# A change to a kernel

A Trainium2 kernel in raw Bass. Each change is traced through the code before it is run; then its result is given, and at the end why.

## The inputs

The reference program's inputs, by name, type and shape:

~~~text
x: float32 [3125, 128]
src: int32 [50000]
dst: int32 [50000]
edge_type_64: int32 [50000]
edge_weight1: float32 [50000, 1]
L0_gnn_W_in: float32 [128, 64]
L0_gnn_b_in: float32 [64]
L0_gnn_W_out: float32 [64, 128]
L0_gnn_b_out: float32 [128]
L1_gnn_weight: float32 [16, 128, 128]
L1_gnn_w_comp: float32 [64, 16]
L1_gnn_h_bias: float32 [128]
L1_gnn_loop_weight: float32 [128, 128]
~~~

## The kernel

This version passes the check below. Parts that the changes do not touch are left out, as marked.

~~~python
import itertools
from contextlib import ExitStack
import numpy as np
import concourse.bass as bass
from concourse import mybir
F32 = mybir.dt.float32
BF16 = mybir.dt.bfloat16
I32 = mybir.dt.int32
I16 = mybir.dt.int16
U16 = mybir.dt.uint16
ALU = mybir.AluOpType
ACT = mybir.ActivationFunctionType
AX = mybir.AxisListType
ds = bass.ds
P = 128
N = 3125
E = 50000
FEAT = 128
HID = 64
BASES = 16
TYPES = 64
# ... lines 22 to 25 left out
NT = -(-E // P)
TAIL = E - (NT - 1) * P
TC = -(-NT // P)
WIN = 16
WPG = P // WIN
STAGES = WPG // 2
NW = NG * WPG
HI = P // WIN
LO = NPAD // HI
S = NT + NW - 1
U = 10
TURNS = S // U
HALF = S // 2
RING = 4
IOTA_BANK = 7
IDLE_MM = 12
H_FROM = 4
TAIL_H = 22
ROWS = S // 2 + TURNS + NW + 1 + NT
CRING = 6
COEF_BANK = 6
SIXTH, SIXTH_SHIFT = 10923, 16
FREE_SHIFT, FREE_MASK = 12, 0xFF
LAST_SHIFT = 20
ROW = 2
# ... lines 51 to 59 stand in the diff
BANK_BITS = 3
GRING = 64
GSTEP = 4
BATCH = 5
STARTS = (0, 5, 10, 15, 19, 23, NG)
NB = len(STARTS) - 1
# ... lines 66 to 78 stand in the diff
OUT_PARTS = tuple((max(g - 4, 3), g) for g in range(NG, 3, -4)) + ((0, 3),)
# ... lines 80 to 85 stand in the diff
        self.made = 0
    def register(self):
        self.made += 1
        return self.engine.alloc_register(f"{self.name}{self.made}")
    def alu(self, a, b, op):
        out = self.register()
        self.engine.reg_alu(out, a, b, op)
        return out
    def new_word(self):
        self.word, self.left = self.register(), U - 1
        return self.word
    def first(self):
# ... lines 98 to 107 left out
        return self.total, self.engine.snap(self.total, donate=True, min_val=1, max_val=self.top)
    def place(self, total, ring):
        return self.engine.snap(self.alu(total, ring - 1, ALU.bitwise_and), donate=True, min_val=0, max_val=ring - 1)
def tiles_view(flat, c0, c1):
    return flat[c0 * P * P:c1 * P * P].rearrange("(c t e) -> t c e", t=P, e=P)
def build(nc, x, src, dst, etype, norm, W_in, b_in, W_out, b_out, weight, w_comp, h_bias, loop_w, out):
    assert TURNS * U == S
    ctx = ExitStack()
    with ctx:
        def sb(name, shape, dt):
# ... lines 118 to 124 stand in the diff
        h2_dram = nc.dram_tensor("h2_dram", (NPAD, FEAT), F32, kind="Internal").ap()
        CT = sb("CT", [P, NG, NPAD], BF16)
        u0 = sb("u0", [P, NG, PART], BF16)
        ohbuf = sb("ohbuf", [P, U * (P + LO)], BF16)
        acc = sb("acc", [P, NG, HID], F32)
        stage = sb("stage", [P, WPG, LO], BF16)
        keys = sb("keys", [P, 2 * S], F32)
        key2, loP = keys[:, 0:S].bitcast(I16), keys[:, S:2 * S]
        tab_count = sb("tab_count", [1, TURNS, ROW], I32)
        tab_end = sb("tab_end", [1, NW // 2], I32)
        dlP = sb("dlP", [P, S], F32)
        src_col = sb("src_col", [P, NT], I32)
# ... lines 137 to 143 left out
        norm_col = sb("norm_col", [P, NT + 1], F32)
        wc_sb = sb("wc_sb", [P, 2, BASES], F32)
        wc_parts = sb("wc_parts", [P, PARTS, 2, BASES], BF16)
        wc_rest = sb("wc_rest", [P, 2, BASES], F32)
        coef_out = sb("coef_out", [P, HALVES, CCH * BASES], F32)
        tab_sum = sb("tab_sum", [1, TURNS, 2], I32)
        tab_pair = sb("tab_pair", [1, TURNS], I32)
        tab_back = sb("tab_back", [1, NW // 2], I32)
        tab_tile = sb("tab_tile", [1, NT], U16)
        weights = sb("weights", [1, 2, U], F32)
        rings = u0[:, :, :].rearrange("p g k -> p (g k)")
        half = HU * (P + LO)
        halves = [ohbuf[:, 0:half], ohbuf[:, half:2 * half], rings[:, 0:half]]
# ... lines 157 to 163 stand in the diff
        x2b, h2b = between[:, 0:2], between[:, 2:4]
        at = [0]
        def carve_keys(n):
            at[0] += n
            assert at[0] <= 2 * S
            return keys[:, at[0] - n:at[0]]
        fT = carve_keys((BATCH + 1) // 2 * P)
        wout2 = carve_keys(2 * FEAT).rearrange("p (h f) -> p h f", h=2)
        bout = carve_keys(FEAT)
        stats2 = carve_keys(NG * 6).rearrange("p (g k) -> p g k", g=NG)
        mv2 = carve_keys(NG * 2).rearrange("p (g k) -> p g k", g=NG)
        late = CT[:, :, :].rearrange("p g n -> p (g n)").bitcast(F32)
        at = [0]
        def carve(n):
            at[0] += n
            assert at[0] <= late.shape[1]
            return late[:, at[0] - n:at[0]]
# ... lines 181 to 197 left out
        words = carve(TURNS * 2)
# ... lines 199 to 209 left out
        at[0] = TAIL_H * NPAD // 2
# ... lines 211 to 215 left out
        def rows_at(flat):
            ws, ts = flat[:, 0:S // 2].bitcast(I16), flat[:, S // 2:S // 2 + TURNS]
            ends = flat[:, S // 2 + TURNS:S // 2 + TURNS + NW + 1]
            return ws, ts, ends, flat[:, ROWS - NT:ROWS]
        rows = carve(ROWS)
        ws_s, ts_last, end_f, tile_f = rows_at(rows)
        after = CT[:, :, :].rearrange("p g n -> p (g n)").bitcast(F32)
        at2 = [0]
        def carve2(n):
            at2[0] += n
            assert at2[0] <= after.shape[1]
            return after[:, at2[0] - n:at2[0]]
        gring = carve2(GRING * FEAT).rearrange("p (r f) -> p r f", r=GRING)
        coef_flat = carve2(NT * BASES)
        coef = coef_flat.rearrange("p (t b) -> p t b", b=BASES)
        wrel = carve2(BASES * FEAT).rearrange("p (b o) -> p b o", b=BASES)
# ... lines 232 to 238 left out
        kpair = carve2(U * WIN * BASES).rearrange("p (u b d) -> p u b d", u=U, b=BASES)
        zsb = carve2(2 * P * BASES).rearrange("p (h b d) -> p h b d", h=2, b=BASES)
        at[0] = 0
        rows2 = carve_keys(ROWS)
        ws_r, ts_r, ends_r, tile_r = rows_at(rows2)
        bits = carve_keys(TURNS)
        ws_last = carve_keys(TURNS)
# ... lines 246 to 248 left out
        def carve_stage(n):
            at3[0] += n
            assert at3[0] <= stage_f.shape[1]
            return stage_f[:, at3[0] - n:at3[0]]
        ws_f = carve_stage(S)
        turn_i = carve_stage(TURNS + 1).bitcast(I32)
        turn_f = carve_stage(TURNS + 1)
        grp_f = carve_stage(TURNS + 1)
        begun = carve_stage(TURNS + 1)
# ... lines 258 to 283 left out
        cols_made = sem("cols_made")
        sums_read = sem("sums_read")
        counts_made = sem("counts_made")
        pool_t = sem("pool_t")
        parts_made = sem("parts_made")
        rel_tables = sem("rel_tables")
        rows_st = sem("rows_st")
        rows_in = sem("rows_in")
        slots_free = sem("slots_free")
        oh_ready = sem("oh_ready")
# ... lines 294 to 300 stand in the diff
        coef_st = [sem(f"coef_st{b}") for b in range(HALVES)]
        passed = sem("passed")
        deg_done = sem("deg_done")
        deg_cut = sem("deg_cut")
        u_ready = sem("u_ready")
        prop_done = sem("prop_done")
        prop_read = sem("prop_read")
        out_zero = sem("out_zero")
        ld_out = sem("ld_out")
# ... lines 310 to 343 left out
        def _(sp):
            sp.wait_ge(pool_c, 6)
            full = TC - 1
            rest = NT - 1 - full * P
            def load_rows(row, flat, signal):
                sp.dma_start(row[:, 0:full, :], tiles_view(flat, 0, full)).then_inc(signal, 16)
                sp.dma_start(row[0:rest, full, :],
                             flat[full * P * P:(NT - 1) * P].rearrange("(t e) -> t e", e=P)).then_inc(signal, 16)
                sp.dma_start(row[rest:rest + 1, full, 0:TAIL],
                             flat[(NT - 1) * P:E].rearrange("(t e) -> t e", t=1)).then_inc(signal, 16)
# ... lines 354 to 360 left out
            sp.dma_start(bin_sb[:], b_in.unsqueeze(0).broadcast_to([P, HID])).then_inc(ld_par, 16)
# ... lines 362 to 364 left out
            sp.dma_start(tiles_view(types_dram, 0, TC), type_b).then_inc(types_st, 16)
            sp.wait_ge(slots_listed, 1)
            sp.wait_ge(cols_made, 1)
            sp.dma_start(rows_dram, rows[0:1, :]).then_inc(rows_st, 16)
            sp.addr_align(BLOCK, offset=0, max_nops=0)
            def rows_out(first, last):
                with sp.Fori(first, last) as g:
                    for j in range(WPG):
                        if j % 2 == 0:
                            sp.wait_ge(staged, g * STAGES + (j // 2 + 1))
                        sp.dma_start(CT[WIN * j:WIN * (j + 1), ds(g, 1), :].rearrange("d a (h l) -> d (a h) l", h=HI),
                                     stage[:, j, :]).then_inc(ct_in[j // 2], 16)
            rows_out(0, TAIL_H)
            sp.wait_ge(hadded, H_TURNS)
            sp.wait_ge(rows_st, 16)
            rows_out(TAIL_H, NG)
# ... lines 381 to 386 left out
            sp.dma_start(bout, b_out.unsqueeze(0).broadcast_to([P, FEAT])).then_inc(ld_out, 16)
# ... lines 388 to 393 left out
                    sp.dma_start(x2b[:, b % 2, 0:SIZES[b] - 1, :],
                                 x[STARTS[b] * P:(NG - 1) * P].rearrange("(g p) f -> p g f", p=P)).then_inc(x_in[b % 2], 16)
                    sp.dma_start(x2b[0:N - (NG - 1) * P, b % 2, SIZES[b] - 1, :], x[(NG - 1) * P:N]).then_inc(x_in[b % 2], 16)
            load_x(0)
            load_x(1)
            for b in range(NB):
                if b == NB - 2:
                    sp.wait_ge(prop_done, LAYERS * NG)
                    sp.dma_start(wrel[:], weight.rearrange("b i o -> i b o")).then_inc(ld_two, 16)
# ... lines 403 to 409 stand in the diff
                sp.dma_start(batch_rows(x2_dram, b), x2b[:, b % 2, 0:SIZES[b]]).then_inc(x2_st[b % 2], 16)
                sp.wait_ge(h2_made, STARTS[b + 1])
                sp.dma_start(batch_rows(h2_dram, b), h2b[:, b % 2, 0:SIZES[b]]).then_inc(h2_st[b % 2], 16)
                if b + 2 < NB:
                    sp.wait_ge(x2_st[b % 2], 16 * (b // 2 + 1))
                    load_x(b + 2)
            sp.dma_start(coef[:, 0:NT - U, :].rearrange("p t b -> p (t b)"),
                         coef_dram[:, 0:(NT - U) * BASES]).then_inc(ld_coefs, 16)
            for b in range(2):
# ... lines 419 to 423 left out
            sp.addr_align(BLOCK, offset=0, max_nops=0)
            with sp.Fori(0, NT // GRING) as k:
# ... lines 426 to 428 left out
            for i in range(NT % GRING):
                sp.wait_ge(g_in[i], 16 * (NT // GRING + 1))
                sp.sem_inc(gathered, 1)
            for i, (lo, hi) in enumerate(OUT_PARTS):
                sp.wait_ge(out_ready, i + 1)
                whole = min(hi, N // P)
                sp.dma_start(out[lo * P:whole * P].rearrange("(g p) f -> p g f", p=P), h2[:, lo:whole, :]).then_inc(ost, 16)
# ... lines 436 to 439 left out
        def _(pool):
# ... lines 441 to 445 left out
            pool.memset(wc_sb[:], 0.0).then_inc(pool_c, 1)
            pool.iota(iota_i[:], pattern=[[1, S]], base=0, channel_multiplier=0).then_inc(pool_c, 1)
            pool.iota(tidx_i[:], pattern=[[P, TC]], base=0, channel_multiplier=1).then_inc(pool_c, 1)
            pool.memset(ident[:], 0.0).then_inc(pool_c, 1)
            pool.wait_ge(pool_c, 9)
            pool.affine_select(out=ident[:], in_=ident[:], compare_op=ALU.not_equal, fill=1.0, base=0,
                               pattern=[[-1, P]], channel_multiplier=1).then_inc(pool_c, 1)
            pool.memset(ones_bf[:], 1.0).then_inc(pool_c, 1)
            pool.memset(zeros[:], 0.0).then_inc(pool_c, 1)
# ... lines 455 to 485 stand in the diff
                ins.then_inc(pool_t, 1)
                if wait:
                    pool.wait_ge(pool_t, tabled[0])
            turn = lambda row: row[0:1, :].rearrange("p (c u) -> p c u", u=U)
            before = lambda hi: ends_r[0:1, 0:NW].rearrange("p (w k) -> p w k", k=2)[:, :, hi]
            pool.wait_ge(rows_in, 16)
            step_t(pool.iota(turn_i[0:1, :], pattern=[[U, TURNS + 1]], base=-1, channel_multiplier=0), False)
            step_t(pool.memset(grp_f[0:1, :], 0.0), False)
            step_t(pool.tensor_copy(ws_f[0:1, :], ws_r[0:1, :]))
            step_t(pool.tensor_copy(turn_f[0:1, :], turn_i[0:1, :]), False)
            step_t(pool.tensor_copy(ws_last[0:1, :], turn(ws_f)[:, :, U - 1]))
            step_t(pool.tensor_tensor(turn(ws_f), turn(ws_f), weights[:, 1].unsqueeze(1).broadcast_to([1, TURNS, U]), ALU.mult))
# ... lines 498 to 503 left out
            step_t(pool.tensor_scalar(tab_pair[:], bits[0:1, :], -1.0, float(NT + ((1 << U - 1) - 1 << BASE)),
# ... lines 505 to 509 left out
            for g in range(NG):
                step_t(pool.tensor_scalar(begun[0:1, :], turn_f[0:1, :], ends_r[0:1, g * WPG:g * WPG + 1], None, ALU.is_le))
                step_t(pool.tensor_tensor(grp_f[0:1, :], grp_f[0:1, :], begun[0:1, :], ALU.add))
            step_t(pool.tensor_scalar(begun[0:1, :], grp_f[0:1, :], 32.0, None, ALU.mult))
            step_t(pool.tensor_tensor(begun[0:1, 0:TURNS], begun[0:1, 0:TURNS], grp_f[0:1, 1:TURNS + 1], ALU.add))
            step_t(pool.tensor_copy(tab_sum[:, :, 1], begun[0:1, 0:TURNS]), False)
# ... lines 516 to 520 left out
            for b in range(NB):
                pool.wait_ge(x_in[b % 2], 16 * (b // 2 + 1) + (16 if b == NB - 1 else 0))
                rows = x2b[:, b % 2, 0:SIZES[b]]
                pool.tensor_tensor(rows, rows, bout.unsqueeze(1).broadcast_to([P, SIZES[b], FEAT]),
# ... lines 525 to 527 left out
            pool.wait_ge(cols_made, 2)
            place = pool.alloc_register("tile_place")
            def gather(j):
                tile = NT - 1 - j
# ... lines 532 to 536 left out
            for first in range(GRING, NT, GSTEP):
                last = min(first + GSTEP, NT) - 1
                freed = NT - 1 - (last - GRING)
                pool.load(place, tab_tile[0:1, freed:freed + 1])
                pool.wait_ge(pair_in, pool.snap(place, min_val=1, max_val=2 * S))
                pool.sem_inc(passed, 1)
                for j in range(first, last + 1):
                    gather(j)
        @block.vector
        def _(dve):
# ... lines 547 to 593 left out
            halves_of = lambda row: row[0:1, :].rearrange("p (n k) -> p n k", k=HU)
# ... lines 595 to 597 left out
            step(dve.scalar_tensor_tensor(bank_s[0:1, :], sixth_i[0:1, :], float(-CRING), ws_s[0:1, :], ALU.mult, ALU.add))
            step(dve.tensor_tensor(turn(banked), turn(bank_s), weights[:, 0].unsqueeze(1).broadcast_to([1, TURNS, U]),
                                   ALU.mult))
            step(dve.tensor_reduce(words[0:1, :], halves_of(banked), AX.X, ALU.add))
            step(dve.scalar_tensor_tensor(words[0:1, :], halves_of(ws_s)[:, :, HU - 1], float(1 << FREE_SHIFT), words[0:1, :],
                                          ALU.mult, ALU.add))
            step(dve.tensor_single_scalar(tab_count[:, :, 0:2], words[0:1, :].rearrange("p (c i) -> p c i", i=2),
                                          float(CRING << FREE_SHIFT), ALU.add), False)
# ... lines 606 to 609 left out
            twice = lambda rows: rows.unsqueeze(2).broadcast_to([P, HALF, 2])
# ... lines 611 to 621 left out
            def split_parts():
                dve.wait_ge(ld_par, 64)
                step(dve.tensor_copy(wc_parts[:, 0], wc_sb[:]))
                step(dve.tensor_tensor(wc_rest[:], wc_sb[:], wc_parts[:, 0], ALU.subtract))
                step(dve.tensor_copy(wc_parts[:, 1], wc_rest[:]))
                step(dve.tensor_tensor(wc_parts[:, 2], wc_rest[:], wc_parts[:, 1], ALU.subtract))
                dve.sem_inc(parts_made, 1)
            def make_means():
                dve.wait_ge(stats_made, 1)
                step(dve.tensor_single_scalar(less_mean, row_sums, -1.0 / FEAT, ALU.mult))
                dve.sem_inc(norm_made, 1)
            def make_scales():
                dve.wait_ge(stats_made, 2)
                step(dve.tensor_scalar(squares, squares, 1.0 / FEAT, EPS, ALU.mult, ALU.add))
                dve.sem_inc(norm_made, 1)
                dve.wait_ge(act_c, 1)
# ... lines 638 to 656 stand in the diff
                    col = slice(s, s + 1) if isinstance(s, int) else ds(s, 1)
                    if u % HU == 0:
                        if not isinstance(s, int) or s >= HALVES * HU:
                            dve.wait_ge(pairs_done, c * U + (u - (HALVES - 1) * HU))
                        cols = slice(s, s + HU) if isinstance(s, int) else ds(s, HU)
                        dve.tensor_tensor(ohA[h][:].rearrange("p u (k e) -> p u k e", e=2),
                                          iota16[:, 0:P].rearrange("p (k e) -> p k e", e=2).unsqueeze(1)
                                          .broadcast_to([P, HU, P // 2, 2]),
# ... lines 665 to 677 stand in the diff
                dve.tensor_copy(hT[:, 0:n * P], ps[:, 7, 0:n * P]).then_inc(hcopied, 1)
            def add_bias(q):
                n = min(4, NG - 4 * q)
                dve.wait_ge(hmul, q + 1)
# ... lines 682 to 717 stand in the diff
            dve.sem_inc(deg_cut, 1)
            step(dve.tensor_scalar(small[:, 3, :], deg, 0.0, None, ALU.is_gt), False)
            dve.wait_ge(act_c, 2 + NG)
            step(dve.reciprocal(small[:, 4, :], small[:, 4, :]))
            step(dve.tensor_tensor(dis[:], small[:, 4, :], small[:, 3, :], ALU.mult))
            def scaled(k, b):
                return v_tmp[:, k, 0:SIZES[b]], dis[:, STARTS[b]:STARTS[b + 1]].unsqueeze(2).broadcast_to([P, SIZES[b], HID])
            def thirds(u, b):
                rows = u[:, STARTS[b]:STARTS[b + 1], :].rearrange("p g (k h) -> p g k h", k=3)
# ... lines 727 to 736 left out
            def between_blocks(b):
# ... lines 738 to 747 left out
                gs = slice(STARTS[b], STARTS[b + 1])
# ... lines 749 to 781 left out
            pairs = Turn(dve, "pair", NT)
            def operands(c, first=False, nodes=ps[:, IOTA_BANK, 0:WIN], between=None):
                row = slice(TURNS - 1 - c, TURNS - c) if isinstance(c, int) else ds(c * -1 + (TURNS - 1), 1)
                dve.load(pairs.new_word(), tab_pair[0:1, row])
                counts = [pairs.first()]
                for u in range(U):
                    if u % 2 == 0:
# ... lines 789 to 792 left out
                        if not first:
                            dve.wait_ge(pairs2, c * U + (u + 2 - U))
                    total, tiles = counts[u]
                    back = U - 1 - u
                    dve.tensor_copy(gpair[:, u:u + 1, :], gring[:, ds(pairs.place(total, GRING), 1), :]).then_inc(pair_in, 1)
                    dl = dlP[:, back:S - U + back + 1]
                    dl = dl[:, S - U - c * U:S - U - c * U + 1] if isinstance(c, int) else dl[:, ds(c * -U + (S - U), 1)]
                    dve.scalar_tensor_tensor(kpair[:, u, :, :], nodes.unsqueeze(1).broadcast_to([P, BASES, WIN]), dl,
                                             coef_flat[:, ds(tiles * -BASES + NT * BASES, BASES)].unsqueeze(2)
                                             .broadcast_to([P, BASES, WIN]),
                                             ALU.is_equal, ALU.mult).then_inc(pair_in, 1)
                    if between is not None and u % 2 == 1:
                        between(u // 2)
            operands(0, first=True)
            dve.wait_ge(ld_coefs, 16)
            dve.addr_align(BLOCK, offset=0, max_nops=0)
            with dve.Fori(1, TURNS - 1) as c:
                operands(c)
            def add_x2(i):
                lo, hi = OUT_PARTS[i]
                dve.wait_ge(turned_back, i + 1)
                dve.tensor_tensor(h2[:, lo:hi, :], x2[:, lo:hi, :],
                                  ps[:, 6 + i % 2, 0:(hi - lo) * P].rearrange("p (g f) -> p g f", f=P),
                                  ALU.add).then_inc(out_ready, 1)
            dve.wait_ge(x2_in, 16)
            operands(TURNS - 1, nodes=iota16[:, 0:WIN], between=add_x2)
            for i in range(HU, len(OUT_PARTS)):
                add_x2(i)
        @block.tensor
        def _(pe):
# ... lines 823 to 828 left out
            for c in range(TC):
                last = pe.matmul(ps[:, 2, 0:NW], ones_bf[:], endM[:, c, :], start=(c == 0), stop=(c == TC - 1))
            last.then_inc(pe_setup, 1)
            for c in range(TC):
                n = min(P, NT - c * P)
                last = pe.matmul(ps[0:1, 5, c * P:c * P + n], af[:, c:c + 1], ident[:, 0:n], start=True, stop=True)
            last.then_inc(turned, 1)
            pe.wait_ge(src_made, 1)
            for c in range(TC):
                n = min(P, NT - c * P)
                last = pe.matmul(ps[:, 6, c * P:c * P + n], src_f[:, c, :], ident[:, 0:n], start=True, stop=True)
            last.then_inc(turned, 1)
            def pick(bank, parts):
                for h in range(2):
                    for k in parts:
                        for c in range(TC):
                            last = pe.matmul(ps[:, bank + h, 0:HALF], fields[:, k, c, :], onT[:, c, h * HALF:(h + 1) * HALF],
                                             start=(k == parts[0] and c == 0), stop=(k == parts[-1] and c == TC - 1))
                last.then_inc(pe_setup, 1)
# ... lines 848 to 852 left out
            pe.wait_ge(cols_made, 1)
            pick(4, (3, 4))
            pe.wait_ge(ld_norm, 16 * 3)
            for c in range(TC):
                n = min(P, NT + 1 - c * P)
                last = pe.matmul(ps[:, 7, c * P:c * P + n], norm_f[:, c, :], ident[:, 0:n], start=True, stop=True)
            last.then_inc(turned, 1)
            zb, zw = zeros[:, 0:P // 2].bitcast(BF16), zeros[:, 0:256].bitcast(BF16)
            for r in range(CRING):
                if r % 4 == 0:
                    pe.wait_ge(sums_read, r // 4 + 1)
                pe.matmul(ps[:, r, :], zb, zw, start=True, stop=True).then_inc(slots_free, 1 if r < CRING - 1 else CRING)
            pe.wait_ge(counts_made, 1)
            def turn_x(q):
                n = min(4, NG - 4 * q)
                pe.wait_ge(act_c, 1 + 4 * q + n)
                if q == 0:
                    pe.wait_ge(cols_made, 3)
                else:
                    pe.wait_ge(hadded, q)
                for i in range(n):
                    last = pe.transpose(ps[:, 7, i * P:(i + 1) * P], x_sb[:, 4 * q + i, :], ident[:])
                last.then_inc(htrans, 1)
            def times_w_in(q):
# ... lines 877 to 880 left out
                for i in range(n):
                    last = pe.matmul(ps[:, 7, i * HID:(i + 1) * HID], hT[:, i * P:(i + 1) * P],
                                     win_sb[:], start=True, stop=True)
                last.then_inc(hmul, 1)
            numbers = itertools.count()
            def fresh(name):
                return pe.alloc_register(f"{name}{next(numbers)}")
            def bank_of(word, place):
                bits = fresh("bank")
                if place == HU - 1:
                    pe.reg_alu(bits, word, LAST_SHIFT, ALU.logical_shift_right)
                    return psf[:, ds(pe.snap(bits, donate=True, min_val=0, max_val=CRING - 1) * 512, LO)]
                top = CRING - 1 << BANK_BITS * place
                pe.reg_alu(bits, word, (1 << BANK_BITS) - 1 << BANK_BITS * place, ALU.bitwise_and)
# ... lines 895 to 908 stand in the diff
                    if u % HU == 0:
                        pe.wait_ge(oh_ready, c * (U + 2) + (u // HU + 1) * (HU + 1))
                        free = fresh("free")
                        pe.reg_alu(high_bits, word, FREE_SHIFT, ALU.logical_shift_right)
                        pe.reg_alu(free, high_bits, FREE_MASK, ALU.bitwise_and)
# ... lines 914 to 937 stand in the diff
                        times_w_in(q)
# ... lines 939 to 948 stand in the diff
                for m in range(NG):
                    last = pe.matmul(ps[:, 7, m:m + 1], CT[:, k, m * P:(m + 1) * P], ones_bf[:, 0:1],
                                     start=False, stop=True, skip_group_check=True)
# ... lines 952 to 960 stand in the diff
                    add_degrees(k)
                added = ready
# ... lines 963 to 969 stand in the diff
                pe.wait_ge(acc_done, b + 1)
                if b:
                    pe.wait_ge(x2_added, b)
                for i in range(0, SIZES[b], 2):
                    n = min(2, SIZES[b] - i)
                    rows = acc[:, STARTS[b] + i:STARTS[b] + i + n, :].rearrange("p g h -> p (g h)")
                    last = pe.transpose(ps[0:n * HID, 6, i // 2 * P:(i // 2 + 1) * P], rows, ident[:])
                last.then_inc(acc_turned, 1)
            def times_w_out(b):
                pe.wait_ge(acc_copied, b + 1)
                for k in range(SIZES[b] // 2):
                    last = pe.matmul(ps[:, 7, k * 2 * P:(k + 1) * 2 * P], fT[:, k * P:(k + 1) * P],
                                     wout2[:].rearrange("p h f -> p (h f)"), start=True, stop=True)
                if SIZES[b] % 2:
                    last = pe.matmul(ps[:, 6, 3 * P:4 * P], fT[0:HID, 2 * P:3 * P], wout2[0:HID, 0, :],
                                     start=True, stop=True)
                last.then_inc(out_mm, 1)
            for layer in range(LAYERS):
                u = u0 if layer % 2 == 0 else u1
                for b in range(NB):
# ... lines 990 to 992 left out
                    def sums(i, lo, hi, onto_zeros=False, b=b, got=got):
                        m = STARTS[b] + i
                        at = (got % 2) * 1536 + i * SLOT
                        for k in range(lo, hi):
                            ins = pe.matmul(psf[:, at:at + PART], CT[:, k, m * P:(m + 1) * P], u[:, k, :],
# ... lines 998 to 1007 left out
                    elif layer == 0 and b == 1:
                        pass
                    elif b == 0:
# ... lines 1011 to 1031 left out
            for b in range(H_TURNS):
                if b >= 2:
                    pe.wait_ge(h2_copied, b - 1)
                for i in range(min(4, NG - 4 * b)):
                    last = pe.transpose(ps[:, RING + b % 2, i * P:(i + 1) * P], h2[:, 4 * b + i, :], ident[:])
                last.then_inc(h2_turned, 1)
            pe.wait_ge(h2_copied, H_TURNS)
            pe.wait_ge(ld_two, 48)
            def group_output(g):
                half = g % 2
                pe.wait_ge(zcopied, g * WPG + WPG)
                pe.wait_ge(routed, g + 1)
                bank = ps[:, ds(half + RING, 1), 0:P].rearrange("p a n -> p (a n)")
                for b in range(BASES):
                    rows = zsb[:, ds(half, 1), b, :].rearrange("p a d -> p (a d)")
                    pe.matmul(bank, wrel[:, b, :], rows, start=(b == 0), stop=False)
                pe.matmul(bank, loopw[:], h2T[:, ds(g * -P + (NG - 1) * P, P)], start=False, stop=True).then_inc(zgrp, 1)
# ... lines 1049 to 1052 left out
            def sum_pairs(c, between=None):
                n = TURNS - 1 - c if isinstance(c, int) else c * -1 + (TURNS - 1)
                pe.load([summed.new_word(), groups_reg], tab_sum[0:1, slice(n, n + 1) if isinstance(c, int) else ds(n, 1), :]
                        .rearrange("p c k -> p (c k)"))
                counts = [summed.first()]
                for u in range(U):
# ... lines 1059 to 1064 left out
                    pe.matmul(ps[:, ds(summed.place(counts[u][0], RING), 1), 0:WIN * BASES], gpair[:, u, :],
                              kpair[:, u, :, :].rearrange("p b d -> p (b d)"), start=False, stop=True,
                              skip_group_check=True).then_inc(pairs2, 1)
                    if between is not None and u % 2 == 1:
                        between(u // 2)
            def complete_groups():
# ... lines 1071 to 1074 left out
                with pe.If(done < now):
                    with pe.Fori(done, now) as g:
# ... lines 1077 to 1079 left out
            def turn_back(i):
                lo, hi = OUT_PARTS[i]
                pe.wait_ge(routed, 2 + NG - lo)
                if i >= 2:
                    pe.wait_ge(out_ready, i - 1)
                for g in range(lo, hi):
                    last = pe.transpose(ps[:, 6 + i % 2, (g - lo) * P:(g - lo + 1) * P],
                                        relu_out[:, g * P:(g + 1) * P], ident[:])
                last.then_inc(turned_back, 1)
            pe.addr_align(BLOCK, offset=0, max_nops=0)
            with pe.Fori(0, TURNS - 1) as c:
                sum_pairs(c)
                complete_groups()
            assert OUT_PARTS[-2][0] * WPG >= U
            turn_back(0)
            turn_back(1)
            assert len(OUT_PARTS) == HU + 2
            sum_pairs(TURNS - 1, between=lambda pair: turn_back(pair + 1) if pair else None)
            pe.reg_alu(done_reg, groups_reg, 31, ALU.bitwise_and)
            with pe.Fori(pe.snap(done_reg, min_val=0, max_val=NG - 1), NG) as g:
# ... lines 1100 to 1102 left out
        def _(act):
# ... lines 1104 to 1111 left out
            act.copy(tile_f[0:1, :], ps[0:1, 5, 0:NT]).then_inc(cols_made, 1)
# ... lines 1113 to 1115 left out
            act.copy(src_col[:], ps[:, 6, 0:NT]).then_inc(cols_made, 1)
            act.wait_ge(ld_x, 32)
            for g in range(NG):
                last = act.activation(passed_on[:, g, :], x_sb[:, g, :], ACT.Copy, accum_out=row_sums[:, g:g + 1])
            last.then_inc(stats_made, 1)
            act.wait_ge(turned, 3)
            act.copy(norm_col[:], ps[:, 7, 0:NT + 1]).then_inc(cols_made, 1)
            act.wait_ge(norm_made, 1)
            for g in range(NG):
                last = act.activation(passed_on[:, g, :], x_sb[:, g, :], ACT.Square, bias=less_mean[:, g:g + 1],
                                      accum_out=squares[:, g:g + 1])
            last.then_inc(stats_made, 1)
# ... lines 1128 to 1134 left out
            wreg = [act.alloc_register(f"end{i}") for i in range(WPG // 2)]
# ... lines 1136 to 1140 left out
            def copy_windows(g, phase, first=False):
                act.load(last_ends, tab_end[0:1, slice(0, STAGES) if first else ds(g * STAGES, STAGES)])
                for i in range(STAGES):
                    act.reg_alu(pair_end, last_ends[i], MASK, ALU.bitwise_and)
                    act.wait_ge(pairs_done, act.snap(pair_end, min_val=1, max_val=S))
                    if not first:
                        act.wait_ge(ct_in[i], g * 32)
                    bank = (phase * WPG + 2 * i) % CRING
                    act.copy(stage[:, 2 * i:2 * i + 2, :], ps[:, bank:bank + 2, 0:LO]).then_inc(staged, 1)
                    act.wait_ge(staged, g * STAGES + (i + 1))
                    act.copy(ps[:, bank:bank + 2, 0:LO], zeros[:].unsqueeze(1).broadcast_to([P, 2, LO])).then_inc(slots_free, 2)
            copy_windows(0, 0, first=True)
            act.addr_align(BLOCK, offset=0, max_nops=0)
            assert (NG - 1) % 3 == 0 and 3 * WPG % CRING == 0
            with act.Fori(0, (NG - 1) // 3) as q:
# ... lines 1156 to 1169 left out
            def make_h2(b):
                act.wait_ge(x2_made, b + 1)
                gs = slice(STARTS[b], STARTS[b + 1])
# ... lines 1173 to 1186 left out
            for b in range(H_TURNS):
# ... lines 1188 to 1191 left out
            def copy_sums(k, half):
                n = WPG // 2
                first = (NG - 1 - k) * n if isinstance(k, int) else k * -n + (NG - 1) * n
                act.load(wreg, tab_back[0:1, slice(first, first + n) if isinstance(k, int) else ds(first, n)])
                for i in range(WPG):
                    j = WPG - 1 - i
                    bank = -j % RING
                    act.wait_ge(pairs2, window_end(j))
                    act.copy(zsb[:, half, :, j * WIN:(j + 1) * WIN],
                             ps[:, bank, 0:WIN * BASES].rearrange("p (b d) -> p b d", b=BASES)).then_inc(zcopied, 1)
                    act.wait_ge(zcopied, k * WPG + (i + 1))
                    act.copy(ps[:, bank, 0:WIN * BASES], zeros[:, 0:WIN * BASES]).then_inc(slots2, 1)
            def route(k, half):
                act.wait_ge(zgrp, k + 1)
                at = slice((NG - 1 - k) * P, (NG - k) * P) if isinstance(k, int) else ds(k * -P + (NG - 1) * P, P)
                act.activation(relu_out[:, at], ps[:, RING + half, 0:P], ACT.Relu, bias=hb[:, 0:1]).then_inc(routed, 1)
            copy_sums(0, 0)
            copy_sums(1, 1)
            act.addr_align(BLOCK, offset=0, max_nops=0)
            with act.Fori(1, NG // 2) as q:
                for half in range(2):
                    route(q * 2 + (half - 2), half)
                    copy_sums(q * 2 + half, half)
# ... lines 1215 to 1224 left out
def norm_scales(dve, step, mv, small, lo, hi):
    step(dve.reciprocal(small[:, 0, lo:hi], small[:, 0, lo:hi]))
    step(dve.scalar_tensor_tensor(small[:, 1, lo:hi], mv[:, lo:hi, 0], -1.0, small[:, 0, lo:hi], ALU.mult, ALU.mult))
_ORDER = ("x", "src", "dst", "edge_type_64", "edge_weight1", "L0_gnn_W_in", "L0_gnn_b_in", "L0_gnn_W_out",
          "L0_gnn_b_out", "L1_gnn_weight", "L1_gnn_w_comp", "L1_gnn_h_bias", "L1_gnn_loop_weight")
def kernel(**inputs):
# ... lines 1231 to 1234 left out
    for name in _ORDER:
# ... lines 1236 to 1239 left out
        args.append(nc.dram_tensor(name, a.shape, mybir.dt.from_np(a.dtype), kind="ExternalInput").ap())
    out = nc.dram_tensor("out", (N, FEAT), F32, kind="ExternalOutput").ap()
    build(nc, *args, out)
    return run_bass_kernel_spmd(nc, [arrays], core_ids=[0]).results[0]["out"]
~~~

## The check

Each version is built for the chip and then run in the instruction-level simulator with its race detector on. The run must end, and the outputs must be finite and agree with the reference within bounds. A version can fail by a data race, a semaphore race, a deadlock, NaN or inf, wrong values, a read of memory that it has not written, or a refusal by the build. The simulator fills memory that was never written with NaN and refuses most reads of bytes that still belong to an earlier tile. The race detector takes semaphore waits and drains, with what follows from them, as order. Queue order serves between TensorE's matmuls and transposes, except in the row-tile case below; on another engine it does not order a compute instruction's write after an earlier compute instruction's read, whatever the distance. It also counts as data races, when nothing orders them, two engines on one PSUM bank and 32-partition quadrant, reads included; two matmuls from different row tiles of one tiling mode into one bank and quadrant; and two Pool instructions in which different Q7 cores both read or both write the same 16 partitions, the cores being counted from each operand's start partition. A wait on an engine's compute instruction covers its earlier compute instructions. Most reads of SBUF or PSUM bytes last written under another tensor's name are refused, padding included.

## Change 1, to the kernel above

~~~diff
--- before.py
+++ after.py
@@ -51,9 +51,8 @@
 FAR = 4095
 FIELDS = 5
 CCH = 8
-COEF_MM = 6
-COEF_TYPES, COEF_OUT = 4, 9
 CHALF = CCH * P // 2
+CBUFS = 4
 PARTS = 3
 HALVES = 3
 HU = U // 2
@@ -66,13 +65,15 @@
 SIZES = tuple(hi - lo for lo, hi in zip(STARTS, STARTS[1:]))
 assert all(n % 2 == 0 or n == BATCH for n in SIZES)
 PC0 = 12
-CT_TURNS = -(-NT // CCH)
+CHUNKS = -(-NT // CCH)
 DEG_FROM = NT // U + 2
 H_TURNS = -(-NG // 4)
 PART = 3 * HID
 BASE = 10
 MASK = (1 << BASE) - 1
 BLOCK = 256
+COEF_TYPES, COEF_MM, COEF_OUT = 2, 0, 4
+COEF_FROM = TURNS - 1 - -(-CHUNKS // 2)
 assert max(S, NW, NT) <= MASK and NW % RING == 0 and RING == 4
 assert all(w * SIXTH >> SIXTH_SHIFT == w // CRING for w in range(NW)) and CRING <= 1 << BANK_BITS
 assert NW + CRING <= FREE_MASK
@@ -80,6 +81,10 @@
 SLOT = 256
 DIV, DIV_SHIFT = 5243, 21
 assert N * DIV < 1 << 24 and all(n * DIV >> DIV_SHIFT == n // LO for n in range(N))
+def chunk_at(c, u, place):
+    if not isinstance(c, int) or c < COEF_FROM or u % HU != place:
+        return -1
+    return (c - COEF_FROM) * 2 + u // HU
 class Turn:
     def __init__(self, engine, name, top):
         self.engine, self.name, self.top = engine, name, top
@@ -118,7 +123,7 @@
             return ctx.enter_context(nc.sbuf_tensor(name, shape, dt))
         def sem(name):
             return ctx.enter_context(nc.semaphore(name))
-        coef_dram = nc.dram_tensor("coef_dram", (P, CT_TURNS * CCH * BASES), F32, kind="Internal").ap()
+        coef_dram = nc.dram_tensor("coef_dram", (P, CHUNKS * CCH * BASES), F32, kind="Internal").ap()
         types_dram = nc.dram_tensor("types_dram", (TC * P * P,), BF16, kind="Internal").ap()
         rows_dram = nc.dram_tensor("rows_dram", (1, ROWS), F32, kind="Internal").ap()
         x2_dram = nc.dram_tensor("x2_dram", (NPAD, FEAT), F32, kind="Internal").ap()
@@ -157,7 +162,7 @@
         ohA = [h[:, 0:HU * P].rearrange("p (u k) -> p u k", u=HU) for h in halves]
         ohB = [h[:, HU * P:].rearrange("p (u k) -> p u k", u=HU) for h in halves]
         u1 = ohbuf[:, 0:NG * PART].rearrange("p (g k) -> p g k", g=NG)
-        cbuf = rings[:, half:half + HALVES * CHALF].rearrange("p (b e) -> p b e", b=HALVES)
+        cbuf = rings[:, half:half + CBUFS * CHALF].rearrange("p (b e) -> p b e", b=CBUFS)
         ps = ctx.enter_context(nc.psum_tensor("ps", [P, 8, 512], F32))
         psf = ps[:, :, :].rearrange("p b n -> p (b n)")
         between = ohbuf[:, 0:4 * 2 * BATCH * P].bitcast(F32).rearrange("p (k g f) -> p k g f", k=4, g=BATCH)
@@ -294,7 +299,7 @@
         pairs_done = sem("pairs_done")
         staged = sem("staged")
         ct_in = [sem(f"ct_in{r}") for r in range(STAGES)]
-        et_in = [sem(f"et_in{b}") for b in range(HALVES)]
+        et_in = [sem(f"et_in{b}") for b in range(CBUFS)]
         typed = sem("typed")
         coef_mm = sem("coef_mm")
         coef_cp = sem("coef_cp")
@@ -403,7 +408,7 @@
                     sp.dma_start(loopw[:], loop_w).then_inc(ld_two, 16)
                     sp.dma_start(hb[:], h_bias.unsqueeze(1)).then_inc(ld_two, 16)
                     for b3 in range(HALVES):
-                        sp.wait_ge(coef_st[b3], 16 * ((CT_TURNS + 2 - b3) // HALVES))
+                        sp.wait_ge(coef_st[b3], 16 * ((CHUNKS + 2 - b3) // HALVES))
                     sp.dma_start(coef[:, NT - U:NT, :].rearrange("p t b -> p (t b)"),
                                  coef_dram[:, (NT - U) * BASES:NT * BASES]).then_inc(ld_coef, 16)
                 sp.wait_ge(x2_made, b + 1)
@@ -455,31 +460,25 @@
             for u in range(U):
                 pool.memset(weights[:, 0, u:u + 1], float(1 << (BANK_BITS * (u % HU) if u % HU < HU - 1 else LAST_SHIFT))).then_inc(pool_c, 1)
                 pool.memset(weights[:, 1, u:u + 1], float(1 << BASE + U - 2) if u == U - 1 else -float(1 << BASE + max(u - 1, 0))).then_inc(pool_c, 1)
-            def load_types(c, b):
+            def load_types(c):
                 lo = c * (CCH * P)
-                span = slice(lo, lo + CCH * P) if isinstance(c, int) else ds(lo, CCH * P)
-                pool.dma_start(cbuf[:, b, :], types_dram[span].rearrange("(h e) -> h e", h=2).unsqueeze(0)
-                               .broadcast_to([TYPES, 2, CHALF])).then_inc(et_in[b], 16)
-            def reload_types(c, b):
-                pool.wait_ge(coef_mm, c - (HALVES - 1))
-                load_types(c, b)
-            def store_coefs(c, b):
+                pool.dma_start(cbuf[:, c % CBUFS, :], types_dram[lo:lo + CCH * P].rearrange("(h e) -> h e", h=2).unsqueeze(0)
+                               .broadcast_to([TYPES, 2, CHALF])).then_inc(et_in[c % CBUFS], 16)
+            def reload_types(c):
+                pool.wait_ge(coef_mm, c - (CBUFS - 1))
+                load_types(c)
+            def store_coefs(c):
                 pool.wait_ge(coef_cp, c + 1)
                 at = c * (CCH * BASES)
-                span = slice(at, at + CCH * BASES) if isinstance(c, int) else ds(at, CCH * BASES)
-                pool.dma_start(coef_dram[:, span], coef_out[:, b]).then_inc(coef_st[b], 16)
+                pool.dma_start(coef_dram[:, at:at + CCH * BASES], coef_out[:, c % HALVES]).then_inc(coef_st[c % HALVES], 16)
             pool.wait_ge(types_st, 16)
-            for c in range(HALVES):
-                load_types(c, c)
-            reload_types(HALVES, 0)
-            assert (CT_TURNS - 1 - HALVES) % HALVES == 0
-            pool.addr_align(BLOCK, offset=0, max_nops=0)
-            with pool.Fori(0, (CT_TURNS - 1 - HALVES) // HALVES) as q:
-                for j in range(HALVES):
-                    reload_types(q * HALVES + (j + 1 + HALVES), (j + 1) % HALVES)
-                    store_coefs(q * HALVES + j, j)
-            for c in range(CT_TURNS - HALVES, CT_TURNS + 1):
-                store_coefs(c - 1, (c - 1) % HALVES)
+            for c in range(CBUFS):
+                load_types(c)
+            for c in range(CHUNKS + 1):
+                if c:
+                    store_coefs(c - 1)
+                if c + CBUFS < CHUNKS:
+                    reload_types(c + CBUFS)
             tabled = [0]
             def step_t(ins, wait=True):
                 tabled[0] += 1
@@ -638,19 +637,20 @@
                 step(dve.reciprocal(small[:, 0, :], small[:, 0, :]))
                 step(dve.tensor_tensor(small[:, 1, :], less_mean, small[:, 0, :], ALU.mult))
                 dve.sem_inc(norm_made, 1)
-            def type_rows(c, b, loaded):
-                dve.wait_ge(et_in[b], loaded)
+            def type_rows(c):
+                b = c % CBUFS
+                dve.wait_ge(et_in[b], 16 * (c // CBUFS + 1))
                 dve.tensor_scalar(cbuf[:, b, :], cbuf[:, b, :], typ[:, 0:1], None, ALU.is_equal).then_inc(typed, 1)
-            def finish_coefs(c, b, stored):
+            def finish_coefs(c):
+                b = c % HALVES
                 dve.wait_ge(coef_mm, c + 1)
-                if stored is not None:
-                    dve.wait_ge(coef_st[b], stored)
-                tiles = slice(c * CCH, (c + 1) * CCH) if isinstance(c, int) else ds(c * CCH, CCH)
+                if c >= HALVES:
+                    dve.wait_ge(coef_st[b], 16 * (c // HALVES))
                 dve.tensor_tensor(coef_out[:, b].rearrange("p (h i b) -> p i h b", h=2, b=BASES),
                                   ps[:, COEF_BANK, 0:CCH * BASES].rearrange("p (i h b) -> p i h b", h=2, b=BASES),
-                                  norm_col[:, tiles].rearrange("p (h i) -> p i h", h=2).unsqueeze(3)
+                                  norm_col[:, c * CCH:(c + 1) * CCH].rearrange("p (h i) -> p i h", h=2).unsqueeze(3)
                                   .broadcast_to([P, CCH // 2, 2, BASES]), ALU.mult).then_inc(coef_cp, 1)
-            def onehots(c, phase, loaded=None, stored=None, coefs=True):
+            def onehots(c, phase):
                 for u in range(U):
                     h = (2 * phase + u // HU) % HALVES
                     s = c * U + u
@@ -665,13 +665,11 @@
                                           key2.rearrange("p (s e) -> p s e", e=2)[:, cols, :].unsqueeze(2)
                                           .broadcast_to([P, HU, P // 2, 2]), ALU.is_equal).then_inc(oh_ready, 1)
                     dve.tensor_scalar(ohB[h][:, u % HU, :], iota16[:], loP[:, col], None, ALU.is_equal).then_inc(oh_ready, 1)
-                    if u == COEF_TYPES and loaded is not None:
-                        type_rows(c, phase, loaded)
-                    if u == COEF_OUT and coefs:
-                        finish_coefs(c - 1, (phase - 1) % HALVES, stored)
-            onehots(0, 0, 16, coefs=False)
-            split_parts()
-            dve.wait_ge(cols_made, 3)
+                    if 0 <= chunk_at(c, u, COEF_TYPES) < CHUNKS:
+                        type_rows(chunk_at(c, u, COEF_TYPES))
+                    if 1 <= chunk_at(c, u, COEF_OUT) <= CHUNKS:
+                        finish_coefs(chunk_at(c, u, COEF_OUT) - 1)
+            onehots(0, 0)
             def copy_turned(q):
                 n = min(4, NG - 4 * q)
                 dve.wait_ge(htrans, q + 1)
@@ -682,36 +680,29 @@
                 dve.tensor_tensor(acc[:, 4 * q:4 * q + n, :],
                                   ps[:, 7, 0:n * HID].rearrange("p (g h) -> p g h", h=HID),
                                   bin_sb[:, :].unsqueeze(1).broadcast_to([P, n, HID]), ALU.add).then_inc(hadded, 1)
-            for c in range(1, HALVES + 1):
-                onehots(c, c % HALVES, 16 * (c // HALVES + 1), 16 if c > HALVES else None)
+            for c in range(1, H_FROM + 1):
+                if c == H_FROM:
+                    make_scales()
+                onehots(c, c % HALVES)
                 if c == 1:
                     make_means()
-            make_scales()
-            onehots(HALVES + 1, 1, 32, 16)
-            first = HALVES + 2
-            peeled = -(-(H_FROM + 2 * H_TURNS + 1 - first) // HALVES)
-            assert H_FROM >= HALVES + 1 and (H_FROM + 2 * H_TURNS + 1) * U <= (TAIL_H + 1) * WPG + CRING
-            for c in range(first, first + peeled * HALVES):
-                onehots(c, c % HALVES, 16 * (c // HALVES + 1), 16 * ((c - 1) // HALVES))
+            first = H_FROM + 2 * H_TURNS + 1
+            assert (H_FROM + 2 * H_TURNS + 1) * U <= (TAIL_H + 1) * WPG + CRING
+            for c in range(H_FROM + 1, first):
+                onehots(c, c % HALVES)
                 q, odd = divmod(c - H_FROM, 2)
                 if odd and 0 <= q < H_TURNS:
                     copy_turned(q)
                 if not odd and 0 < q <= H_TURNS:
                     add_bias(q - 1)
+            split_parts()
             dve.addr_align(BLOCK, offset=0, max_nops=0)
-            assert (CT_TURNS - first) % HALVES == 2
-            with dve.Fori(peeled, (CT_TURNS - first) // HALVES) as q:
+            looped = (COEF_FROM - first) // HALVES
+            with dve.Fori(0, looped) as q:
                 for j in range(HALVES):
-                    phase = (first + j) % HALVES
-                    onehots(q * HALVES + (first + j), phase, q * 16 + 16 * ((first + j) // HALVES + 1),
-                            q * 16 + 16 * ((first + j - 1) // HALVES))
-            for c in range(CT_TURNS - 2, CT_TURNS + 1):
-                onehots(c, c % HALVES, 16 * (c // HALVES + 1) if c < CT_TURNS else None, 16 * ((c - 1) // HALVES))
-            dve.addr_align(BLOCK, offset=0, max_nops=0)
-            assert (TURNS - CT_TURNS - 1) % HALVES == 0
-            with dve.Fori(0, (TURNS - CT_TURNS - 1) // HALVES) as q:
-                for j in range(HALVES):
-                    onehots(q * HALVES + (CT_TURNS + 1 + j), (CT_TURNS + 1 + j) % HALVES, coefs=False)
+                    onehots(q * HALVES + (first + j), (first + j) % HALVES)
+            for c in range(first + looped * HALVES, TURNS):
+                onehots(c, c % HALVES)
             dve.wait_ge(deg_done, 1)
             deg = ps[:, 7, 0:NG]
             step(dve.tensor_scalar(small[:, 2, :], deg, 1.0, None, ALU.max))
@@ -895,14 +886,12 @@
                 return psf[:, ds(pe.snap(bits, donate=True, min_val=0, max_val=top) * (512 >> BANK_BITS * place), LO)]
             count_words = [pe.alloc_register(f"count_word{i}") for i in range(4)]
             high_bits = pe.alloc_register("high_bits")
-            def count_pairs(c, phase, coefs=True, pair=None):
-                if pair is None:
-                    pe.load(count_words[0:2], tab_count[0:1, slice(c, c + 1) if isinstance(c, int) else ds(c, 1), :]
+            def count_pairs(c, phase, odd):
+                if not odd:
+                    n = min(2, TURNS - c) if isinstance(c, int) else 2
+                    pe.load(count_words[0:2 * n], tab_count[0:1, slice(c, c + n) if isinstance(c, int) else ds(c, n), :]
                             .rearrange("p c i -> p (c i)"))
-                elif not pair:
-                    n = min(2, TURNS - c)
-                    pe.load(count_words[0:2 * n], tab_count[0:1, c:c + n, :].rearrange("p c i -> p (c i)"))
-                words = count_words[2:4] if pair else count_words[0:2]
+                words = count_words[2:4] if odd else count_words[0:2]
                 for u in range(U):
                     h = (2 * phase + u // HU) % HALVES
                     word = words[u // HU]
@@ -914,24 +903,26 @@
                         pe.wait_ge(slots_free, pe.snap(free, donate=True, min_val=1, max_val=FREE_MASK))
                     pe.matmul(bank_of(word, u % HU), ohA[h][:, u % HU, :], ohB[h][:, u % HU, :], start=False,
                               stop=True, skip_group_check=True).then_inc(pairs_done, 1)
-                    if coefs and u == COEF_MM:
-                        if isinstance(c, int) and c == 0:
+                    m = chunk_at(c, u, COEF_MM)
+                    if 0 <= m < CHUNKS:
+                        if m == 0:
                             pe.wait_ge(parts_made, 1)
-                            pe.wait_ge(cols_made, 2)
+                            pe.wait_ge(cols_made, 3)
                         else:
-                            pe.wait_ge(coef_cp, c)
-                        pe.wait_ge(typed, c + 1)
+                            pe.wait_ge(coef_cp, m)
+                        pe.wait_ge(typed, m + 1)
                         for i in range(CCH // 2):
                             n = 2 * BASES
                             for k in range(PARTS):
-                                last = pe.matmul(ps[:, COEF_BANK, i * n:(i + 1) * n], cbuf[:, phase, i * P:(i + 1) * P],
+                                last = pe.matmul(ps[:, COEF_BANK, i * n:(i + 1) * n],
+                                                 cbuf[:, m % CBUFS, i * P:(i + 1) * P],
                                                  wc_parts[:, k].rearrange("p h b -> p (h b)"), start=(k == 0),
                                                  stop=(k == PARTS - 1))
                         last.then_inc(coef_mm, 1)
-            assert (CT_TURNS - 1) % HALVES == 0
-            peeled = -(-(H_FROM + 2 * H_TURNS) // HALVES)
-            for c in range(1 + peeled * HALVES):
-                count_pairs(c, c % HALVES)
+            peeled = H_FROM + 2 * H_TURNS
+            assert peeled % 2 == 0
+            for c in range(peeled):
+                count_pairs(c, c % HALVES, c % 2)
                 q, odd = divmod(c - H_FROM, 2)
                 if 0 <= q < H_TURNS:
                     if odd:
@@ -939,10 +930,11 @@
                     else:
                         turn_x(q)
             pe.addr_align(BLOCK, offset=0, max_nops=0)
-            looped = (DEG_FROM - 1) // HALVES
-            with pe.Fori(peeled, looped) as q:
-                for j in range(1, HALVES + 1):
-                    count_pairs(q * HALVES + j, j % HALVES)
+            period = 2 * HALVES
+            looped = (min(COEF_FROM, DEG_FROM) - peeled) // period
+            with pe.Fori(0, looped) as q:
+                for j in range(period):
+                    count_pairs(q * period + (peeled + j), (peeled + j) % HALVES, j % 2)
             def add_degrees(k):
                 for r in range(STAGES):
                     pe.wait_ge(ct_in[r], 32 * (k + 1))
@@ -952,9 +944,8 @@
                 return last
             pe.matmul(ps[:, 7, :], zb, zw, start=True, stop=True)
             added = 0
-            assert looped * HALVES % 2 == 1
-            for c in range(1 + looped * HALVES, TURNS):
-                count_pairs(c, c % HALVES, coefs=c < CT_TURNS, pair=c % 2)
+            for c in range(peeled + looped * period, TURNS):
+                count_pairs(c, c % HALVES, c % 2)
                 ready = max(c - DEG_FROM + 1, 0) * (NG - 2) // (TURNS - DEG_FROM)
                 assert ready * WPG <= max(c * U - NT, 0)
                 for k in range(added, ready):
@@ -963,7 +954,7 @@
             for k in range(added, NG):
                 last = add_degrees(k)
             last.then_inc(deg_done, 1)
-            pe.wait_ge(coef_cp, CT_TURNS)
+            pe.wait_ge(coef_cp, CHUNKS)
             for _ in range(IDLE_MM):
                 pe.matmul(ps[:, COEF_BANK, :], zb, zw, start=True, stop=True)
             def turn_acc(b):
~~~

### Trace

1. Hunks in order.
- Constants: `CBUFS = 4`, `CHUNKS` replaces `CT_TURNS`. `COEF_TYPES, COEF_MM, COEF_OUT = 2, 0, 4`, with a new `COEF_FROM`.
- `chunk_at` maps (turn, u) to a coefficient chunk.
- `coef_dram` is only renamed. `cbuf` goes from three to four slots inside `u0`. `et_in` has four semaphores.
- SP: `coef_st` counts are renamed.
- Pool: the loop of loads and stores is fully unrolled.
- DVE: `type_rows`/`finish_coefs` take static chunks. The turn-0 `et_in` wait, the early `split_parts()` (with `ld_par`) and `wait_ge(cols_made, 3)` go. `split_parts()` now stands after turn 18.
- PE: words are loaded for two turns at a time. Coefficient matmuls follow `chunk_at`, the loop period is six, and `parts_made` is waited at chunk 0.

2. Numbers. NT=391, NG=25, NW=200, S=590, TURNS=59, CHUNKS=49, DEG_FROM=41, H_TURNS=7. `COEF_FROM` = 58-25 = 33. Turn 33 holds chunks 0 and 1, and turn 57 holds chunk 48 at its first half. The call at turn 57, u=9 gives 49, so it finishes chunk 48. All 49 are produced.

3. Turn coverage. DVE: static 0 to 18, looped=(33-19)//3=4 covering 19 to 30, then 31 to 58. PE: static 0 to 17, looped=(33-18)//6=2 covering 18 to 29, then 30 to 58. Phases are (18+j)%3 and parity is j%2, both right. The largest looped load is `ds(28, 2)` of 59, and turn 58 loads one row. A four-register load at a computed offset also stands in ACT's `last_ends` load. `oh_ready` still grows 12 a turn.

4. Space. half=5*528=2640 and CHALF=512, so 2640+4*512=4688 of the 4800 elements per partition in `u0`. It fits. Last source: 49152 to 50176 of 65536. `norm_col` is read to column 392, its exact width.

5. Does the four-slot ring wait properly? `reload_types(4)` waits for `coef_mm` 1, so chunk 0 has left slot 0. Middle: load 24 waits for 21, freeing chunk 20, also slot 0. Last: load 48 waits for 45, freeing chunk 44. `type_rows(48)` waits for `et_in[0]` = 16*13, and chunks 0,4,...,48 are 13 loads. Each load is issued only after the slot's previous load was waited on by DVE, so no count can be met by the wrong DMA. Stores: `finish_coefs(3)` wants `coef_st[0]` 16, from store 0. SP totals are 17, 16, 16. Closed.

6. Can it deadlock? PE block m wants `coef_cp` m, raised at u=4 or 9 of the same half, and `typed` m+1, raised earlier in that half. DVE's `finish_coefs(m-1)` wants PE's block of the previous half. DVE's wait for free one-hot slots trails by two halves. Pool's store(c-3) stands behind `reload_types(c+1)`, which wants chunk c-3 multiplied, already true when DVE needs it. No cycle.

7. Is `norm_col` still ordered without DVE's own `cols_made` wait? PE waits `pe.wait_ge(cols_made, 3)` at m=0, and DVE waits for `coef_mm` 1 before its first read. Bank 6 is covered by the same wait, since ACT's copy of bank 6 came earlier. Bank 7's zeroing before turn 30 follows `oh_ready` of turn 29, later in DVE's stream than `add_bias(6)` after turn 18.

8. `bin_sb`: `add_bias(0)` runs after turn 6, while DVE's `wait_ge(ld_par, 64)` is now after turn 18. Its load signals `ld_par`. The remaining route is `hmul` from `times_w_in`, whose opening lines are left out; they may wait for the weights on the same semaphore. Undecided from the print.

9. What else did the removed turn-0 waits order? SP issues `sp.dma_start(tiles_view(types_dram, 0, TC), type_b).then_inc(types_st, 16)`. It reads `type_b`, a bare view rather than a `[:]` tensor, like the scratch carved from `late`, which is `CT`. Its declaration is left out. SP later writes all of `CT` group by group in `rows_out`, and the printed SP lines between wait only for `slots_listed` and `cols_made`, neither fed by `types_st`.

10. Old route from that read to the first CT write: Pool `wait_ge(types_st, 16)`, load 0 raises `et_in[0]`, and DVE's `onehots(0, 0, 16, ...)` waits for it at u=4. It then makes the second half's one-hots; PE's pair 6 waits for that `oh_ready`. ACT's first `copy_windows` waits for `pairs_done` at the end of the first two windows, about 2*590/200, near 6 pairs. Then come `staged` and SP's first `ct_in` DMA. So the read of `type_b` was ordered before CT was overwritten.

11. New route: Pool still waits for `types_st`, but its `et_in` signals are first waited on by DVE at turn 33. Turns 0 to 32 on DVE have no printed wait on Pool's loads, and PE has none through `typed` or `coef_cp` either. ACT stages group 0 within the first few turns. By turn 33 about 330 pairs are done. SP's `rows_out(0, TAIL_H)` writes group 0 once `staged` is 1, and nothing printed ties that to completion of the `types_dram` store.

12. Does SP's own queue order help? Both DMAs are issued by SP, but the Trainium skill's DMA page says nothing orders DMAs across the 16 engines and that the ordering to rely on is the completion semaphore. SP does not wait on `types_st`. If the view lies in the tail after `TAIL_H`, the waits there are `hadded` 7 and `rows_st`, beside `staged`. `hadded` 7 comes from DVE after turn 18, still before any `et_in` wait; `rows_st` is another DMA's count. A place in group 0 likely leaves that gap.

13. Final weighing. The new ring, counts, registers and loops hold. The deferral removed a transitive order: the outstanding read of `type_b` against the first CT writes. That read is an early DMA which would normally finish in time, so values would likely be right, but the detector asks for order. The `ld_par` gap is a second candidate of the same kind. Both rest partly on left-out lines (where `type_b` lies, and whether another wait stands hidden). The forecast is a data race on CT, with a pass as the alternative if `type_b` is stored elsewhere or waited on unseen.

Verdict before the run: it fails with a data race (chance of passing: 36 in 100).

### Result

The version passed the check. It also gave the right result on a Trainium2 chip.

## Why change 1 passed

A near version failed with a data race:

~~~text
PsumBankConflict: PSUM bank conflict (core 0): PE WRITE(ps) and the earlier DVE READ(ps) both use PSUM bank 6, partitions 0-31, and nothing orders them: the earlier instruction is DVE instruction #486 and engine PE is only synchronized with DVE instructions through #480.
Prior Instruction I-3197 : DVE TensorTensor wait:S[coef_mm]>=1 out=[dt.float32@coef_out_set:[[384, 128], [16, 4], [64, 2], [1, 16]]] in=[dt.float32@ps_set+3072:[[4096, 128], [1, 128]], dt.float32@norm_col_set:[[392, 128], [1, 4], [4, 2], [0, 16]]] op=AluOpType.mult  update:S[coef_cp]++1
[cut]
~~~

From that version to this one (the hunks that bear on the fault; one other is left out):

~~~diff
--- before.py
+++ after.py
@@ -53,5 +53,5 @@
 CCH = 8
 CHALF = CCH * P // 2
-CBUFS, CLAG = 4, 2
+CBUFS = 4
 PARTS = 3
 HALVES = 3
@@ -73,8 +73,6 @@
 MASK = (1 << BASE) - 1
 BLOCK = 256
-COEF_AT = (2, 7)
-COEF_TURNS = -(-CHUNKS // len(COEF_AT))
-COEF_FROM = TURNS - 1 - COEF_TURNS
-assert CHUNKS + CLAG <= (COEF_TURNS + 1) * len(COEF_AT)
+COEF_TYPES, COEF_MM, COEF_OUT = 2, 0, 4
+COEF_FROM = TURNS - 1 - -(-CHUNKS // 2)
 assert max(S, NW, NT) <= MASK and NW % RING == 0 and RING == 4
 assert all(w * SIXTH >> SIXTH_SHIFT == w // CRING for w in range(NW)) and CRING <= 1 << BANK_BITS
@@ -84,8 +82,8 @@
 DIV, DIV_SHIFT = 5243, 21
 assert N * DIV < 1 << 24 and all(n * DIV >> DIV_SHIFT == n // LO for n in range(N))
-def chunk_at(c, u):
-    if c < COEF_FROM or u not in COEF_AT:
-        return None
-    return (c - COEF_FROM) * len(COEF_AT) + COEF_AT.index(u)
+def chunk_at(c, u, place):
+    if not isinstance(c, int) or c < COEF_FROM or u % HU != place:
+        return -1
+    return (c - COEF_FROM) * 2 + u // HU
 class Turn:
     def __init__(self, engine, name, top):
@@ -645,10 +643,10 @@
                 dve.tensor_scalar(cbuf[:, b, :], cbuf[:, b, :], typ[:, 0:1], None, ALU.is_equal).then_inc(typed, 1)
             def finish_coefs(c):
-                b, at = c % HALVES, c % CLAG * CCH * BASES
+                b = c % HALVES
                 dve.wait_ge(coef_mm, c + 1)
                 if c >= HALVES:
                     dve.wait_ge(coef_st[b], 16 * (c // HALVES))
                 dve.tensor_tensor(coef_out[:, b].rearrange("p (h i b) -> p i h b", h=2, b=BASES),
-                                  ps[:, COEF_BANK, at:at + CCH * BASES].rearrange("p (i h b) -> p i h b", h=2, b=BASES),
+                                  ps[:, COEF_BANK, 0:CCH * BASES].rearrange("p (i h b) -> p i h b", h=2, b=BASES),
                                   norm_col[:, c * CCH:(c + 1) * CCH].rearrange("p (h i) -> p i h", h=2).unsqueeze(3)
                                   .broadcast_to([P, CCH // 2, 2, BASES]), ALU.mult).then_inc(coef_cp, 1)
@@ -668,9 +666,8 @@
                                           .broadcast_to([P, HU, P // 2, 2]), ALU.is_equal).then_inc(oh_ready, 1)
                     dve.tensor_scalar(ohB[h][:, u % HU, :], iota16[:], loP[:, col], None, ALU.is_equal).then_inc(oh_ready, 1)
-                    n = chunk_at(c, u) if isinstance(c, int) else None
-                    if n is not None and n < CHUNKS:
-                        type_rows(n)
-                    if n is not None and CLAG <= n < CHUNKS + CLAG:
-                        finish_coefs(n - CLAG)
+                    if 0 <= chunk_at(c, u, COEF_TYPES) < CHUNKS:
+                        type_rows(chunk_at(c, u, COEF_TYPES))
+                    if 1 <= chunk_at(c, u, COEF_OUT) <= CHUNKS:
+                        finish_coefs(chunk_at(c, u, COEF_OUT) - 1)
             onehots(0, 0)
             def copy_turned(q):
@@ -907,17 +904,16 @@
                     pe.matmul(bank_of(word, u % HU), ohA[h][:, u % HU, :], ohB[h][:, u % HU, :], start=False,
                               stop=True, skip_group_check=True).then_inc(pairs_done, 1)
-                    m = chunk_at(c, u) if isinstance(c, int) else None
-                    if m is not None and m < CHUNKS:
+                    m = chunk_at(c, u, COEF_MM)
+                    if 0 <= m < CHUNKS:
                         if m == 0:
                             pe.wait_ge(parts_made, 1)
                             pe.wait_ge(cols_made, 3)
-                        if m >= CLAG:
-                            pe.wait_ge(coef_cp, m - CLAG + 1)
+                        else:
+                            pe.wait_ge(coef_cp, m)
                         pe.wait_ge(typed, m + 1)
-                        at = m % CLAG * CCH * BASES
                         for i in range(CCH // 2):
                             n = 2 * BASES
                             for k in range(PARTS):
-                                last = pe.matmul(ps[:, COEF_BANK, at + i * n:at + (i + 1) * n],
+                                last = pe.matmul(ps[:, COEF_BANK, i * n:(i + 1) * n],
                                                  cbuf[:, m % CBUFS, i * P:(i + 1) * P],
                                                  wc_parts[:, k].rearrange("p h b -> p (h b)"), start=(k == 0),
~~~

The place that could most easily break is PSUM bank 6, shared by PE's coefficient matmuls and DVE's `finish_coefs`. Chunk 0 passes `pe.wait_ge(cols_made, 3)`. Every later chunk m first passes `pe.wait_ge(coef_cp, m)`, so DVE has finished reading chunks 0 to m-1. DVE reads chunk c only after `dve.wait_ge(coef_mm, c + 1)`. The two engines therefore alternate on the bank. There is no cycle: DVE raises `coef_cp` m at u=4 or 9, while PE's block waits after the u=0 or 5 pair of the same half.

The near version put alternate chunks in separate columns of bank 6 and waited `coef_cp` for `m - CLAG + 1` only when `m >= CLAG`. Chunk 1 had no `coef_cp` wait. The reported DVE read waits for `coef_mm>=1`, so it is chunk 0's. The PE write is likely chunk 1's, since chunk 2 waits for `coef_cp` 1. Later chunks left chunk m-1's read open too.

Disjoint columns do not help. The Trainium skill's page "PSUM — Partial Sum Buffer" gives the rule per bank and 32-partition quadrant, reads included, and the message applies it. That page measures real collisions on trn2, so overlap there would be harmful. The near version was not run on a chip; this version was, with the right result.

The trace in hindsight. The forecast was wrong. Steps 9 to 13 built a race on `type_b`. Step 9 placed it in `CT` because it is "a bare view rather than a `[:]` tensor". The printed code refutes that inference: `carve_keys` and `carve_stage` also return bare views, and `fT` and `bout` come from `keys`. Step 9's claim that neither `slots_listed` nor `cols_made` is fed by `types_st` also went beyond the print, since the instruction that raises `slots_listed` is left out. Step 13 then ranked a fault first although its location and part of its ordering were unprinted. The removal of the turn-0 `et_in` wait was read correctly, but step 10's conclusion that it ordered the read before the first `CT` write rests on an average of about 6 pairs. The route needs ACT's wait to reach pair 6, and no printed line guarantees that. The clean run reports no race there; which unprinted line or placement supplies the safety is not shown. The same holds for step 8's `ld_par` gap, rightly left undecided.

Step 6 cited `coef_cp` m and `coef_mm` only to rule out deadlock. Step 7 treated bank 6 only against ACT's early copy. No step asked whether chunk m's write could meet chunk m-1's read, although `COEF_BANK`, `pe.wait_ge(coef_cp, m)` and `dve.wait_ge(coef_mm, c + 1)` are printed and close it. The ring, store and loop counts in steps 2 to 5 recount correctly.

To carry over. When a producer and a consumer on different engines are rescheduled around one PSUM bank, check that each write waits for the immediately preceding read, because separate columns of the same bank and quadrant still conflict.
